# A change to a kernel

A Trainium2 kernel in raw Bass. Each change is traced through the code before it is run; then its result is given, and at the end why.

## The inputs

From the reference program:

~~~python
kernel_name = 'mk_seq_preln_d4_jaxref_r8_61da82'
~~~

The reference program's inputs, by name, type and shape:

~~~text
L0_attn_x: float32 [4, 512, 128]
L0_attn_Wq: float32 [128, 128]
L0_attn_Wk: float32 [128, 128]
L0_attn_Wv: float32 [256, 128]
L0_attn_Wg: float32 [256, 128]
L0_attn_Wgk1: float32 [32, 128]
L0_attn_Wgk2: float32 [128, 32]
L0_attn_bgk2: float32 [128]
L0_attn_Wout: float32 [128, 256]
L0_attn_rms_w: float32 [64]
L0_ffn_w_gate: float32 [16, 128]
L0_ffn_w1_e: float32 [16, 64, 128]
L0_ffn_w3_e: float32 [16, 64, 128]
L0_ffn_w2_e: float32 [16, 128, 64]
L0_ffn_w1_s: float32 [128, 128]
L0_ffn_w3_s: float32 [128, 128]
L0_ffn_w2_s: float32 [128, 128]
L1_attn_q_a: float32 [16, 128, 64]
L1_attn_q_b: float32 [16, 64, 8]
L1_attn_k_a: float32 [16, 128, 64]
L1_attn_k_b: float32 [16, 64, 8]
L1_attn_v_w: float32 [128, 128]
L1_attn_v_b: float32 [128]
L1_attn_o_w: float32 [128, 128]
L1_attn_o_b: float32 [128]
L1_ffn_up: float32 [8, 256, 128]
L1_ffn_gate: float32 [8, 256, 128]
L1_ffn_down: float32 [8, 128, 256]
L1_ffn_router: float32 [8, 128]
L1_ffn_w_up_s: float32 [256, 128]
L1_ffn_w_gate_s: float32 [256, 128]
L1_ffn_w_down_s: float32 [128, 256]
L2_attn_ln1_g: float32 [128]
L2_attn_ln1_b: float32 [128]
L2_attn_ln2_g: float32 [128]
L2_attn_ln2_b: float32 [128]
L2_attn_ca_sub_w: float32 [2, 384, 128]
L2_attn_ca_Wl_w: float32 [1, 2]
L2_attn_ca_W_w: float32 [384, 128]
L2_attn_ca_B_w: float32 [384, 128]
L2_attn_ca_sub_b: float32 [2, 384]
L2_attn_ca_Wl_b: float32 [1, 2]
L2_attn_ca_W_b: float32 [384]
L2_attn_ca_B_b: float32 [384]
L2_attn_cp_sub_w: float32 [2, 128, 128]
L2_attn_cp_Wl_w: float32 [1, 2]
L2_attn_cp_W_w: float32 [128, 128]
L2_attn_cp_B_w: float32 [128, 128]
L2_attn_cp_sub_b: float32 [2, 128]
L2_attn_cp_Wl_b: float32 [1, 2]
L2_attn_cp_W_b: float32 [128]
L2_attn_cp_B_b: float32 [128]
L2_attn_cf_sub_w: float32 [2, 512, 128]
L2_attn_cf_Wl_w: float32 [1, 2]
L2_attn_cf_W_w: float32 [512, 128]
L2_attn_cf_B_w: float32 [512, 128]
L2_attn_cf_sub_b: float32 [2, 512]
L2_attn_cf_Wl_b: float32 [1, 2]
L2_attn_cf_W_b: float32 [512]
L2_attn_cf_B_b: float32 [512]
L2_attn_cm_sub_w: float32 [2, 128, 512]
L2_attn_cm_Wl_w: float32 [1, 2]
L2_attn_cm_W_w: float32 [128, 512]
L2_attn_cm_B_w: float32 [128, 512]
L2_attn_cm_sub_b: float32 [2, 128]
L2_attn_cm_Wl_b: float32 [1, 2]
L2_attn_cm_W_b: float32 [128]
L2_attn_cm_B_b: float32 [128]
L2_ffn_w1_w: float32 [512, 128]
L2_ffn_w1_s: float32 [512]
L2_ffn_w2_w: float32 [512, 128]
L2_ffn_w2_s: float32 [512]
L2_ffn_h1_w: float32 [512, 512]
L2_ffn_h1_s: float32 [512]
L2_ffn_h2_w: float32 [512, 512]
L2_ffn_h2_s: float32 [512]
L2_ffn_w3_w: float32 [128, 512]
L2_ffn_w3_s: float32 [128]
L3_attn_Wq: float32 [1024, 128]
L3_attn_bq: float32 [1024]
L3_attn_Wk: float32 [1024, 128]
L3_attn_bk: float32 [1024]
L3_attn_Wv: float32 [1024, 128]
L3_attn_bv: float32 [1024]
L3_attn_Wo: float32 [128, 1024]
L3_attn_bo: float32 [128]
L3_ffn_wg: float32 [128, 8]
L3_ffn_w1: float32 [8, 128, 512]
L3_ffn_b1: float32 [8, 512]
L3_ffn_w2: float32 [8, 512, 128]
L3_ffn_b2: float32 [8, 128]
~~~

## The kernel

This version passes the check below. Parts that the changes do not touch are left out, as marked.

~~~python
from contextlib import ExitStack
import concourse.bass as bass
from concourse import mybir
import numpy as np
STAGES = (0, 1, 2, 3, 4, 5, 6, 7)
ALU = mybir.AluOpType
ACT = mybir.ActivationFunctionType
AX = mybir.AxisListType
F32 = mybir.dt.float32
F32R = mybir.dt.float32r
BF16 = mybir.dt.bfloat16
U32 = mybir.dt.uint32
P = 128
B, S, D = 4, 512, 128
TPC = S // P
NT = B * TPC
T = B * S
H8, HD8 = 16, 8
# ... lines 19 to 27 left out
        self.eng, self.sem, self.base, self.total, self.n = eng, sem, base, total, 0
# ... lines 29 to 32 left out
    def wait(self, n=None):
# ... lines 34 to 39 left out
class Shared:
    def __init__(self, nc, ctx, weights, extra):
        self.nc, self.weights, self.extra = nc, weights, extra
        self.x = ctx.enter_context(nc.sbuf_tensor("x_resid", [P, NT, D], F32))
# ... lines 44 to 46 left out
        self.mhalf = ctx.enter_context(nc.sbuf_tensor("mhalf", [P, NT], F32))
# ... lines 48 to 56 left out
    def sem(self, name):
        s = self.sems.enter_context(self.nc.semaphore(name))
        self.fresh.append(s)
        return s
# ... lines 61 to 71 left out
    def spare(self, ctx, name, stage, n):
# ... lines 73 to 78 left out
        return ctx.enter_context(self.nc.sbuf_tensor(name, [P, n], F32))[:, :]
    def gen(self, w):
        out, at = {}, 0
        for name, n in L2_SEGMENTS:
            out[name] = w["sub0"][:, at:at + n]
# ... lines 84 to 96 left out
class LayerNorm:
    def __init__(self, sh, ctx, tag, ps=None, src=None, keep=None, affine=None, split=False):
# ... lines 99 to 106 left out
        sem = lambda n: sh.sem(f"{tag}_{n}")
        self.stats = sb("ln_stats", [P, NT, 6])
        self.mv = sb("ln_mv", [P, NT, 2])
        self.rstd = sb("ln_rstd", [P, NT])
        self.xn = keep if keep is not None else sb("ln_xn", [P, 2, TPC, D])
        self.s_stats, self.s_mv = sem("ln_stats_done"), sem("ln_moments_done")
        self.s_eps, self.s_rstd = sem("ln_eps_added"), sem("ln_rstd_done")
        self.s_xn, self.s_T, self.ready = sem("ln_scaled"), sem("ln_transposed"), sem("xnT_ready")
    def xn_tile(self, c, i):
        return self.xn[:, c * TPC + i, :] if self.keep is not None else self.xn[:, c % 2, i, :]
    def vector(self, dve):
        nc = self.sh.nc
        for t in range(NT):
# ... lines 120 to 123 left out
        dve.wait_ge(self.s_stats, NT)
        nc.vector.bn_aggr(self.mv[:, NT - 1, :], self.stats[:, NT - 1, :]).then_inc(self.s_mv, 1)
        for t in range(NT):
            c, i = divmod(t, TPC)
            if i == 0:
                dve.wait_ge(self.s_rstd, c + 1)
                if c >= 2 and self.keep is None:
                    dve.wait_ge(self.s_T, c - 1)
            nc.vector.tensor_scalar(self.xn_tile(c, i), self.src[:, t, :], self.mv[:, t, 0:1],
                                    self.rstd[:, t:t + 1], ALU.subtract, ALU.mult).then_inc(self.s_xn, 1)
# ... lines 134 to 140 left out
    def scaled(self, dve, c):
        dve.wait_ge(self.s_rstd, c + 1)
        if c >= 2 and self.keep is None:
            dve.wait_ge(self.s_T, c - 1)
        for i in range(TPC):
            t = c * TPC + i
            self.sh.nc.vector.tensor_scalar(self.xn_tile(c, i), self.src[:, t, :], self.mv[:, t, 0:1],
                                            self.rstd[:, t:t + 1], ALU.subtract, ALU.mult).then_inc(self.s_xn, 1)
# ... lines 149 to 159 left out
    def rstd_of(self, pool, c):
# ... lines 161 to 163 left out
        nc.gpsimd.tensor_scalar(self.rstd[:, ts], self.mv[:, ts, 1], LN_EPS, 1.0,
                                ALU.add, ALU.mult).then_inc(self.s_eps, 1)
        pool.wait_ge(self.s_eps, c + 1)
        nc.gpsimd.tensor_tensor(self.rstd[:, ts], self.rstd[:, ts], self.sh.mhalf[:, ts],
                                ALU.pow).then_inc(self.s_rstd, 1)
    def turned(self, pe, c, ps=None):
# ... lines 170 to 173 left out
        for i in range(TPC):
            pe.wait_ge(self.s_xn, c * TPC + i + 1)
# ... lines 176 to 178 left out
    def copied(self, act, c, ps=None):
# ... lines 180 to 182 left out
        if self.split and self.affine:
            nc.scalar.activation(self.hi[:, c * S:(c + 1) * S], ps, ACT.Identity, bias=self.affine[1],
# ... lines 185 to 187 left out
        if self.affine:
            last = nc.scalar.activation(dst, ps, ACT.Identity, bias=self.affine[1], scale=self.affine[0])
# ... lines 190 to 210 left out
    def scalar(self, which=None):
# ... lines 212 to 218 left out
def ranks(nc, st, rank, s, before, gt, eq, parts=(0, 1, 2)):
    n, e = s.shape[1], s.shape[2]
    mine = s.unsqueeze(3).broadcast_to([P, n, e, e])
    other = s.unsqueeze(2).broadcast_to([P, n, e, e])
    if 0 in parts:
        st.did(nc.vector.tensor_tensor(gt, other, mine, ALU.is_gt))
    if 1 in parts:
        st.then(nc.vector.tensor_tensor(eq, other, mine, ALU.is_equal))
        st.then(nc.vector.tensor_tensor(eq, eq, before.unsqueeze(1).broadcast_to([P, n, e, e]), ALU.mult))
# ... lines 228 to 242 left out
def gated_linear_attention(sh, stage, heads=4, dk=32, dv=64, rank=32, gate_norm=32.0, rms_eps=1e-5):
    nc, w, tag = sh.nc, sh.w(stage), f"s{stage}"
    E, W = heads * dv, P // TPC
# ... lines 246 to 248 left out
    MUL, ADD, SUB = ALU.mult, ALU.add, ALU.subtract
    with ExitStack() as ctx:
        sb = lambda m, shape, dt=F32: ctx.enter_context(nc.sbuf_tensor(f"{tag}_{m}", shape, dt))
        sem = lambda m: sh.sem(f"{tag}_{m}")
# ... lines 253 to 255 left out
        ln = LayerNorm(sh, ctx, tag, [ps_o[:, 0, :], ps_o[:, 1, :]])
# ... lines 257 to 262 left out
        near = sb("near_pairs", [P, 2, TPC, heads, W])
# ... lines 264 to 269 left out
        it, ij = sb("iota_t", [P, W], mybir.dt.int32), sb("iota_j", [P, W], mybir.dt.int32)
        ix = sb("iota_xor", [P, W], mybir.dt.int32)
        ft, fj, fx = sb("query_no", [P, W]), sb("key_no", [P, W]), sb("xor", [P, W])
        later, below = sb("later", [P, W]), sb("below", [P, W])
        low = [m for m in GLA_LEVELS if m < W]
        zq = sb("scaled_q_by_head", [P, len(low), heads, S // 2])
        turn = sb("wait_carrier", [P, 1])
        masks = sb("masks", [P, len(low) + 1, W])
# ... lines 278 to 299 left out
        HALF = heads * W // 2
        def low_place(m, i, k):
            if m == low[0]:
                return ps_a[k:k + W, i, place[m]:place[m] + HALF]
            return ps_a[k:k + W, bank_of[m], i * HALF:(i + 1) * HALF]
# ... lines 305 to 322 left out
        part = lambda k: slice(k * TPC * heads // 2, (k + 1) * TPC * heads // 2)
# ... lines 324 to 347 left out
        def _(pool):
            nc.gpsimd.iota(it[:, :], pattern=[[1, W]], base=0, channel_multiplier=0).then_inc(s_const, 1)
            nc.gpsimd.iota(ij[:, :], pattern=[[0, W]], base=0, channel_multiplier=1).then_inc(s_const, 1)
# ... lines 351 to 407 left out
        def _(pe):
# ... lines 409 to 442 left out
            windows_of = [(i, k) for i in range(TPC) for k in range(0, P, W)]
            def same(c):
# ... lines 445 to 448 left out
                for i, k in windows_of:
                    at = i * P + k
                    last = nc.tensor.matmul(ps_a[k:k + W, bank_of[0], i * P:(i + 1) * P], kT[:, c % 2, at:at + W],
                                            qx[:, c % 2, :, at:at + W], start=True, stop=True)
# ... lines 453 to 469 left out
            def within(c, m):
# ... lines 471 to 475 left out
                for i, k in windows_of:
                    at = i * P + k
                    last = nc.tensor.matmul(low_place(m, i, k), zkq[:, FAR + n, at:at + W],
                                            zq[:, n, :, at // 2:(at + W) // 2], start=True, stop=True)
# ... lines 480 to 581 left out
        def _(act):
# ... lines 583 to 596 left out
            def softplus(c):
# ... lines 598 to 600 left out
                nc.scalar.activation(soft[:, :], soft[:, :], ACT.Ln, bias=1.0).then_inc(s_soft, 1)
# ... lines 602 to 640 left out
            def windows(c):
                act.wait_ge(s_step, (c + 1) * LOW)
                for k in range(TPC):
                    rows = slice(k * W, (k + 1) * W)
# ... lines 645 to 704 left out
        def _(dve):
            def make_masks():
                mk = Steps(dve, s_mask, 0, 7 + 3 * len(low))
                dve.wait_ge(s_const, 2)
                mk.then(nc.vector.tensor_scalar(ij[:, :], ij[:, :], W - 1, None, ALU.bitwise_and))
# ... lines 710 to 770 left out
            def near_first(c):
# ... lines 772 to 774 left out
                nc.vector.tensor_tensor(near_of(c), ps_a[:, bank_of[0], :].rearrange("p (a t) -> p a t", t=W),
                                        masks[:, len(low), :].unsqueeze(1).broadcast_to([P, TPC * heads, W]),
                                        MUL).then_inc(s_first, 1)
            def near_level(c, m):
# ... lines 779 to 788 left out
                mask = later_half(masks[:, n, :].unsqueeze(1).broadcast_to([P, TPC * heads, W]))
# ... lines 790 to 920 left out
def route_groups(nc, st, part, s, comb, before, gt, eq, small, groups=4, top_groups=2, top=4):
# ... lines 922 to 942 left out
    if part == 2:
        wide = allowed.unsqueeze(2).broadcast_to([P, n, g])
        st.then(nc.vector.tensor_tensor(by_group(masked), by_group(s), wide, ALU.mult))
        st.then(nc.vector.scalar_tensor_tensor(out=by_group(masked), in0=wide, scalar=-1.0, in1=by_group(masked),
                                               op0=ALU.add, op1=ALU.add))
    if part in (2, 3, 4):
        ranks(nc, st, rank, masked, before[:, :, :], gt[:, :, :, :], eq[:, :, :, :], (part - 2,))
    if part == 5:
        st.then(nc.vector.scalar_tensor_tensor(out=masked, in0=rank, scalar=top - 0.5, in1=s,
                                               op0=ALU.is_lt, op1=ALU.mult))
# ... lines 953 to 955 left out
        st.then(nc.vector.tensor_tensor(comb, masked, total.broadcast_to([P, TPC, e]), ALU.mult))
ROUTE_TOP1_STEPS = (1, 2, 2, 1, 5)
ROUTE_GROUPS_STEPS = (5, 6, 3, 2, 2, 5, 5)
def routed_ffn(sh, stage, n_exp, f_exp, f_shared, score_func, route, part_steps):
# ... lines 960 to 966 left out
    with ExitStack() as ctx:
        sb = lambda n, shape, dt=F32: ctx.enter_context(nc.sbuf_tensor(f"{tag}_{n}", shape, dt))
        sem = lambda n: sh.sem(f"{tag}_{n}")
# ... lines 970 to 976 left out
        ln = LayerNorm(sh, ctx, tag, [ps_comb[0], ps_yT], split=True)
# ... lines 978 to 991 left out
        scores = sb("scores", [P, NT, n_exp])
# ... lines 993 to 995 left out
        before = sb("before", [P, n_exp, n_exp], BF16)
# ... lines 997 to 1122 left out
        def _(act):
# ... lines 1124 to 1133 left out
            nc.scalar.activation(scores[:, TPC:NT, :], ps_logits(1, B - 1), score_func).then_inc(s_scores, 1)
# ... lines 1135 to 1161 left out
        def _(dve):
# ... lines 1163 to 1192 left out
            for n in range(total):
# ... lines 1194 to 1197 left out
                if u < n_shared:
                    nc.vector.tensor_tensor(hidden[:, n % DEEP, :], silu[:, n % 2, :], ps_up[n % 2][:, :],
                                            ALU.mult).then_inc(s_hidden, 1)
                else:
                    nc.vector.tensor_tensor(gated[:, n % 2, :], silu[:, n % 2, :], ps_up[n % 2][:, :],
                                            ALU.mult).then_inc(s_gated, 1)
                    dve.wait_ge(s_gated, gated_before(n) + 1)
                    nc.vector.tensor_tensor(hidden[:, n % DEEP, :], gated[:, n % 2, :], ps_comb[n % 2][:, :],
                                            ALU.mult).then_inc(s_hidden, 1)
# ... lines 1207 to 1216 left out
def ternary_ffn(sh, stage, hid=512):
    nc, w, tag = sh.nc, sh.w(stage), f"s{stage}"
    n = hid // P
    with ExitStack() as ctx:
        sb = lambda m, shape, dt=F32: ctx.enter_context(nc.sbuf_tensor(f"{tag}_{m}", shape, dt))
        sem = lambda m: sh.sem(f"{tag}_{m}")
# ... lines 1223 to 1227 left out
        ln = LayerNorm(sh, ctx, tag, ps_t, split=True)
# ... lines 1229 to 1353 left out
        def _(dve):
# ... lines 1355 to 1359 left out
            for k in range(n):
                nc.vector.tensor_tensor(w3s[:, k, :], w["w3"][:, k * D:(k + 1) * D], w["w3_s"],
                                        ALU.mult).then_inc(s_w3, 1)
# ... lines 1363 to 1366 left out
            for c in range(B):
                for f in range(n):
# ... lines 1369 to 1371 left out
                    nc.vector.scalar_tensor_tensor(out=h0[:, f, :], in0=ps_b[f % 2][:, :],
                                                   scalar=w["w2_s"][:, f:f + 1], in1=silu[:, f % 2, :],
                                                   op0=ALU.mult, op1=ALU.mult).then_inc(s_h0, 1)
# ... lines 1375 to 1388 left out
QUADS = H8 // 4
UNITS = 12
EXPS = 6
def max_units(u):
    if u < 4:
        return [(u, TPC - 1, 0)]
    if u < 8:
        return [(u - 4, 0, 0), (u - 4, 2, P)]
    return [(u - 8, 1, 0)]
def score_units(r):
    if r < 2:
        return [(2 * r + b, 0, b * S) for b in range(2)]
    if r < 4:
        return [(2 * (r - 2) + b, j, b * S + at) for j, at in ((1, 0), (3, S - P)) for b in range(2)]
    return [(2 * (r - 4) + b, 2, b * S) for b in range(2)]
def prob_place(x, j):
    if j == 2:
        return 4, x * 2 * P
    return x // 2 + 2 * (j != 0), x % 2 * S + (S - P) * (j == 3)
TEMPLATE = [
    ("max", 0, 9), ("max", 0, 10), ("exp_done", 1, 1), ("k_stack", -1, None), ("exp", 1, 1), ("exp", 1, 2),
    ("max", 0, 11), ("pv", 2, 0), ("oT", 3, None), ("max", -1, 0), ("max", -1, 1), ("oT_done", 3, None),
    ("exp", 1, 3), ("exp_done", 1, 2), ("less", 0, None), ("maxT", 0, None), ("pv", 2, 1), ("max", -1, 2),
    ("max", -1, 3), ("y_done", 3, None), ("exp", 1, 4), ("y", 3, None), ("v_done", 1, None), ("pv", 2, 2),
    ("exp_done", 1, 3), ("exp_done", 1, 4), ("v", 1, None), ("pv", 2, 3), ("max", -1, 4), ("pv_done", 2, None),
    ("exp", 1, 5), ("max", -1, 5), ("q", -2, None), ("max", -1, 6), ("q_stack", -2, None), ("max", -1, 7),
    ("exp", 0, 0), ("turn", 2, None), ("max", -1, 8), ("norm", 2, None), ("exp_done", 1, 5), ("exp_done", 0, 0),
    ("k", -2, None),
]
def causal_plan():
    plan, total = [], B * QUADS
    for q in range(-3, total + 4):
        for name, lag, part in TEMPLATE:
            c, g = divmod(q - lag, QUADS)
            if not 0 <= q - lag < total:
                continue
            if name in ("max", "exp", "exp_done", "pv"):
                plan.append((name, q - lag, part))
            elif name in ("v", "v_done") and g == 0 or name in ("oT", "oT_done", "y", "y_done") and g == QUADS - 1:
                plan.append((name, c))
            elif name not in ("v", "v_done", "oT", "oT_done", "y", "y_done"):
# ... lines 1430 to 1436 stand in the diff
    sem = lambda m: sh.sem(f"{tag}_{m}")
    stacks = [sb("q_stack", [P, SLOTS, S], F32R), sb("k_stack", [P, SLOTS, S], F32R)]
    low = sb("low_rows_hi", [P, 2, S], F32R)
    row, row24 = sb("row_number", [P, 1], mybir.dt.int32), sb("row_part", [P, 1])
    sel, one = sb("low_rows", [P, 2]), sb("max_row", [P, 1])
    bias, low_bias = sb("qk_bias", [P, 2, QUADS]), sb("low_rows_bias", [P, 2, QUADS])
    v32 = sb("v_and_one", [P, 2, TPC, H8, 32])
    mask = sb("mask_qk", [P, S])
    junk = sb("masked_scores", [P, 2, S], BF16)
    wide = sb("max_wide", [P, 2, TPC, 4, 32])
    oq = sb("o_quad", [P, S])
    recip = sb("recip", [P, TPC, 4])
    o = sb("o", [P, TPC, D])
    oT = ln.xn[:, 0, :, :].rearrange("p i d -> p (i d)")
    s_row, s_mask, s_ones, s_wide = sem("row_numbers"), sem("mask_made"), sem("ones_made"), sem("max_cleared")
    s_setup = sem("setup_steps")
    s_proj, s_low, s_stack = sem("qk_projected"), sem("low_rows_hi_done"), sem("stack_ready")
    s_v, s_v32 = sem("v_projected"), sem("v_in_sbuf")
    s_max, s_neg, s_maxT, s_sub = sem("scores_for_max"), sem("max_done"), sem("max_transposed"), sem("max_in_stack")
    s_sc, s_exp, s_cut, s_pv = sem("scores_less_max"), sem("exp_done"), sem("probs_ready"), sem("pv_done")
    s_oq, s_turn = sem("o_quad_in_sbuf"), sem("o_quad_transposed")
    s_rec, s_norm = sem("recip_done"), sem("o_normalised")
    s_oT, s_oTs, s_y, s_x = sem("o_transposed"), sem("oT_in_sbuf"), sem("y_ready"), sem("x_updated")
    s_bias = sem("o_bias_added")
    SETUP = 6 + 4
    plan = causal_plan()
    odd = [item for item in plan if item[0] in ("q", "k", "maxT", "v", "oT", "y")]
    block = ctx.enter_context(nc.Block())
    def emptied(item):
        what, n = item[0], item[1]
        if what in "qk":
            return s_stack, 2 * n + "qk".index(what) + 1
        return {"maxT": s_sub, "v": s_v32, "oT": s_oTs, "y": s_x}[what], n + 1
    @block.sync
    def _(sp):
        if extra:
            sp.dma_start(extra[0], extra[1]).then_inc(extra[2], 16)
        sh.load_next(sp, stage)
# ... lines 1475 to 1493 stand in the diff
                                    o_bias.unsqueeze(1).broadcast_to([P, TPC, D]), ALU.add).then_inc(s_bias, 1)
        pool.wait_ge(ln.s_lo, 1)
        for c in range(1, B):
            ln.low_part_by(nc.gpsimd, pool, c)
        for q in range(B * QUADS):
            for r in range(EXPS):
                pool.wait_ge(s_exp, EXPS * q + r + 1)
                two = probs[:, q % 2, min(r, 4), :].rearrange("p (b n) -> p b n", b=2)
                if r < 2:
                    diags = [two[:, :, 0:P]]
                elif r < 4:
                    diags = [two[:, :, 0:P], two[:, :, S - P:]]
                else:
                    diags = [two[:, r - 4, :].rearrange("p (b n) -> p b n", b=2)[:, :, 0:P]]
                for diag in diags:
                    last = nc.gpsimd.affine_select(out=diag, in_=diag, compare_op=ALU.is_ge, fill=0.0, base=0,
                                                   pattern=[[0, diag.shape[1]], [1, P]], channel_multiplier=-1)
                last.then_inc(s_cut, 1)
        if hs is not None:
            for c in range(B):
                ts = slice(c * TPC, (c + 1) * TPC)
                pool.wait_ge(s_x, c + 1)
                nc.gpsimd.tensor_tensor(sh.x[:, ts, :], sh.x[:, ts, :], hs[:, ts, :], ALU.add)
    @block.tensor
    def _(pe):
        pe.wait_ge(sh.wsem[stage], 16)
        before_tensor(pe)
        pe.wait_ge(s_wst, 2)
        def odd_bank(item):
            k = odd.index(item)
            if k:
                pe.wait_ge(*emptied(odd[k - 1]))
        def project(item):
            what, q = item
            c, g = divmod(q, QUADS)
            odd_bank(item)
            pe.wait_ge(ln.s_lo, c + 1)
            (w_hi, w_lo), at, cs = wst["qk".index(what)], slice(g * P, (g + 1) * P), slice(c * S, (c + 1) * S)
            nc.tensor.matmul(pm[:, :], w_hi[:, at], ln.hi[:, cs], start=True, stop=False)
            nc.tensor.matmul(pm[:, :], w_lo[:, at], ln.hi[:, cs], start=False, stop=False)
# ... lines 1534 to 1573 left out
        def pv(q, j):
# ... lines 1575 to 1581 left out
            for x in range(4):
                slab, at = prob_place(x, j)
                last = nc.tensor.matmul(po[32 * x:32 * x + 32, j * P:S], v32[:, c % 2, j, 4 * g + x, :],
# ... lines 1585 to 1595 left out
            pe.wait_ge(s_norm, QUADS * (item[1] + 1))
            for i in range(TPC):
                last = nc.tensor.transpose(pm[:, i * P:(i + 1) * P], o[:, i, :], sh.ident[:, :])
            last.then_inc(s_oT, 1)
        def project_out(item):
            odd_bank(item)
            if out_ready and item[1] == 0:
                pe.wait_ge(*out_ready)
            for i in range(TPC):
                last = nc.tensor.matmul(pm[:, i * P:(i + 1) * P], oT[:, i * P:(i + 1) * P], wo, start=True, stop=True)
            last.then_inc(s_y, 1)
        for item in plan:
            if item[0] in ("q", "k"):
                project(item)
            elif item[0] == "v":
                pe.wait_ge(s_ones, 2)
                values(item)
            elif item[0] == "max":
                scores_for_max(*item[1:])
            elif item[0] == "maxT":
                max_transposes(item)
            elif item[0] == "exp":
                scores_less_max(*item[1:])
            elif item[0] == "pv":
                pv(*item[1:])
            elif item[0] == "turn":
                turn(item[1])
            elif item[0] == "oT":
                turn_out(item)
            elif item[0] == "y":
                project_out(item)
    @block.scalar
    def _(act):
        before_scalar(act)
        act.wait_ge(s_setup, SETUP)
        for item in plan:
            if item[0] in ("q", "k"):
                q, k = item[1], "qk".index(item[0])
                g = q % QUADS
                act.wait_ge(s_proj, 2 * q + k + 1)
                if q:
# ... lines 1637 to 1648 stand in the diff
                    half = slice((r - 4) * S, (r - 3) * S)
                    nc.scalar.activation(probs[:, q % 2, 4, half].rearrange("p (b n) -> p b n", b=2),
                                         p2[n % 2][:, :].rearrange("p (b n) -> p b n", b=2)[:, :, 0:2 * P],
                                         ACT.Exp, scale=scale).then_inc(s_exp, 1)
            elif item[0] == "pv_done":
                act.wait_ge(s_pv, item[1] + 1)
                nc.scalar.copy(oq[:, :], po[:, :]).then_inc(s_oq, 1)
            elif item[0] == "oT_done":
                act.wait_ge(s_oT, item[1] + 1)
                nc.scalar.copy(oT, pm[:, :]).then_inc(s_oTs, 1)
    @block.vector
    def _(dve):
        dve.wait_ge(s_row, 1)
        st = Steps(dve, s_setup, 0, SETUP)
        st.then(nc.vector.tensor_scalar(row[:, :], row[:, :], 24, None, ALU.bitwise_and))
        st.then(nc.vector.tensor_copy(row24[:, :], row[:, :]))
        st.did(nc.vector.tensor_scalar(sel[:, 0:1], row24[:, :], 16.0, None, ALU.is_equal))
        st.did(nc.vector.tensor_scalar(sel[:, 1:2], row24[:, :], 8.0, None, ALU.is_equal))
        st.did(nc.vector.tensor_scalar(one[:, :], row24[:, :], 24.0, None, ALU.is_equal))
        st.then(nc.vector.memset(bias[:, 0, :], 0.0))
        def set_bias():
            if qk_bias is None:
                st.did(nc.vector.memset(bias[:, 0, :], 0.0))
                st.then(nc.vector.tensor_copy(bias[:, 1, :], one[:, :].broadcast_to([P, QUADS])))
            else:
                st.did(nc.vector.tensor_copy(bias[:, 0, :], qk_bias[:, 0:QUADS]))
                st.then(nc.vector.tensor_tensor(bias[:, 1, :], qk_bias[:, QUADS:2 * QUADS],
                                                one[:, :].broadcast_to([P, QUADS]), ALU.add))
            for k in range(2):
                st.did(nc.vector.tensor_scalar(low_bias[:, k, :], bias[:, k, :], sel[:, k:k + 1], None, ALU.mult))
            st.wait()
        if qk_bias is None:
            set_bias()
        before_vector(dve)
        if qk_bias is not None:
            set_bias()
        st.end()
        dve.wait_ge(s_mask, 2)
        dve.wait_ge(s_wide, 1)
        resid = sh.x if hs is None else hs
        for item in plan:
            if item[0] in ("q_stack", "k_stack"):
                q, k = item[1], "qk".index(item[0][0])
                g = q % QUADS
                dve.wait_ge(s_low, 2 * q + k + 1)
# ... lines 1694 to 1701 stand in the diff
                if c >= 2:
                    dve.wait_ge(s_pv, QUADS * (c - 1))
                nc.vector.tensor_tensor(v32[:, c % 2, :, :, 0:HD8],
                                        pm[:, :].rearrange("p (i h d) -> p i h d", i=TPC, h=H8),
                                        v_bias.rearrange("p (h d) -> p h d", h=H8).unsqueeze(1).broadcast_to(
                                            [P, TPC, H8, HD8]), ALU.add).then_inc(s_v32, 1)
            elif item[0] == "max":
                _, q, u = item
                m = UNITS * q + u
                dve.wait_ge(s_max, m + 1)
                if u == 0 and q >= 2:
                    dve.wait_ge(s_maxT, q - 1)
                for x, i, at in max_units(u):
                    n = (i + 1) * P
                    last = nc.vector.tensor_tensor_reduce(out=junk[:, m % 2, at:at + n], in0=p1[m % 2][:, at:at + n],
                                                          in1=mask[:, S - n:S], scale=1.0, scalar=-3.0e38,
                                                          op0=ALU.add, op1=ALU.max,
                                                          accum_out=wide[:, q % 2, i, x, 24:25])
                last.then_inc(s_neg, 1)
            elif item[0] == "less":
                q = item[1]
                dve.wait_ge(s_maxT, q + 1)
                rows = stacks[0][:, q % SLOTS, :]
                nc.vector.tensor_tensor(rows, rows.bitcast(F32), pm[:, :], ALU.subtract).then_inc(s_sub, 1)
            elif item[0] == "norm":
                q = item[1]
                c, g = divmod(q, QUADS)
                quad = po[:, :].rearrange("p (t x d) -> p t x d", t=TPC, x=4)
                dve.wait_ge(s_turn, q + 1)
                nc.vector.reciprocal(recip[:, :, :], quad[:, :, :, HD8]).then_inc(s_rec, 1)
                dve.wait_ge(s_rec, q + 1)
                if g == 0 and c >= 1:
                    dve.wait_ge(s_oT, c)
                nc.vector.tensor_tensor(
                    o[:, :, 32 * g:32 * g + 32].rearrange("p t (x d) -> p t x d", x=4), quad[:, :, :, 0:HD8],
                    recip[:, :, :].unsqueeze(3).broadcast_to([P, TPC, 4, HD8]), ALU.mult).then_inc(s_norm, 1)
            elif item[0] == "y_done":
                d = item[1]
                dve.wait_ge(s_y, d + 1)
                dve.wait_ge(s_bias, d + 1)
# ... lines 1742 to 1744 left out
def low_rank_attention(sh, stage):
    nc, w, tag = sh.nc, sh.w(stage), f"s{stage}"
    R = 64
    with ExitStack() as ctx:
# ... lines 1749 to 1752 left out
        wst = [ctx.enter_context(nc.sbuf_tensor(f"{tag}_w_stacked_{m}", [P, 2, H8, 4, HD8], F32R)) for m in ("hi", "lo")]
        s_zero, s_prod, s_whi, s_wlo = (sh.sem(f"{tag}_{m}") for m in ("w_cleared", "factors_multiplied", "weff_hi_ready",
                                                                       "weff_lo_ready"))
        ln = LayerNorm(sh, ctx, tag, p1, split=True)
        probs = ctx.enter_context(nc.sbuf_tensor(f"{tag}_probs", [P, 2, 5, 1024], F32))
        def factors_tensor(pe):
            for h in range(H8):
                for k in range(2):
                    rows = slice(k * R, (k + 1) * R)
                    product = nc.tensor.matmul(p2[k][:, h * HD8:(h + 1) * HD8],
                                               w["a"][rows, h * D:(h + 1) * D], w["b"][rows, h * HD8:(h + 1) * HD8],
                                               start=True, stop=True)
                    if h == H8 - 1:
                        product.then_inc(s_prod, 1)
            ln.tensor(pe)
        def factors_scalar(act):
            act.wait_ge(s_zero, 2)
            for k in range(2):
                act.wait_ge(s_prod, k + 1)
                nc.scalar.copy(wst[0][:, k, :, 0:3, :], p2[k][:, 0:D].rearrange("p (h d) -> p h d", h=H8).unsqueeze(
                    2).broadcast_to([P, H8, 3, HD8])).then_inc(s_whi, 1)
            ln.scalar(act)
        def weights_vector(dve):
            ln.vector(dve)
            dve.wait_ge(sh.wsem[stage], 16)
            for k in range(2):
                dve.wait_ge(s_whi, k + 1)
                nc.vector.tensor_tensor(wst[1][:, k, :, 0:3, :],
                                        p2[k][:, 0:D].rearrange("p (h d) -> p h d", h=H8).unsqueeze(2).broadcast_to(
                                            [P, H8, 3, HD8]),
                                        wst[0][:, k, :, 0:3, :].bitcast(F32), ALU.subtract).then_inc(s_wlo, 1)
            ln.low_part(dve, 0)
        def norm_gpsimd(pool):
            for part in wst:
                nc.gpsimd.memset(part[:, :, :, 3, :].bitcast(F32), 0.0).then_inc(s_zero, 1)
            ln.gpsimd(pool)
        def weights_gpsimd(pool):
            pool.wait_ge(sh.wsem[stage], 16)
        flat = [[part[:, k, :, :, :].rearrange("p h r d -> p (h r d)") for part in wst] for k in range(2)]
        causal_attention(sh, stage, ctx, ln, probs, p1, p2, po, pm, flat, None, s_wlo, w["v"], w["o"],
                         w["v_b"], w["o_b"], HD8 ** -0.5, factors_scalar, weights_vector, factors_tensor,
                         norm_gpsimd, weights_gpsimd)
L2_SEGMENTS = [("ca_w", 3 * D), ("ca_b", 2 * QUADS + D), ("cp_w", D), ("cp_b", D), ("cf_w", 512), ("cf_b", 4),
               ("cm_w", 512), ("cm_b", D)]
def generated_attention(sh, stage):
    nc, w, tag = sh.nc, sh.w(stage), f"s{stage}"
    width = sum(n for _, n in L2_SEGMENTS)
    with ExitStack() as ctx:
        bank = lambda m, shape=(P, S): ctx.enter_context(nc.psum_tensor(f"{tag}_{m}", list(shape), F32))
        sem = lambda m: sh.sem(f"{tag}_{m}")
        p1 = [bank(f"for_max{i}") for i in range(2)]
# ... lines 1804 to 1810 stand in the diff
        ln = LayerNorm(sh, ctx, tag, p1, src=sh.hs, affine=(w["ln1_g"], w["ln1_b"]), split=True)
        gen = sh.gen(w)
        wst = [ctx.enter_context(nc.sbuf_tensor(f"{tag}_w_stacked_{m}", [P, 2, H8, 4, HD8], F32R)) for m in ("hi", "lo")]
        probs = ctx.enter_context(nc.sbuf_tensor(f"{tag}_probs", [P, 2, 5, 1024], F32))
        s_extra = sem("generators_loaded")
        flat = probs[:, :, :, :].rearrange("p a x n -> p (a x n)")
        sub1, W, bias = (flat[:, k * width:(k + 1) * width] for k in range(3))
        def three_times(k):
            return gen["ca_w"][:, k * D:(k + 1) * D].rearrange("p (h d) -> p h d", h=H8).unsqueeze(
                2).broadcast_to([P, H8, 3, HD8])
        first = sum(m for _, m in L2_SEGMENTS[:2])
        halves = [slice(0, first), slice(first, width)]
        def params_vector(dve):
            outer.vector(dve)
            dve.wait_ge(outer.s_xn, NT)
            for c in range(B):
                ln.stats_of(dve, c)
            for c in range(2):
                ln.scaled(dve, c)
            dve.wait_ge(s_tanh, 1)
            nc.vector.tensor_tensor(w["sub0"][:, halves[0]], w["sub0"][:, halves[0]], W[:, halves[0]],
                                    ALU.mult).then_inc(s_gen, 1)
            dve.wait_ge(s_gen, 1)
            nc.vector.tensor_tensor(w["sub0"][:, halves[0]], w["sub0"][:, halves[0]], bias[:, halves[0]],
                                    ALU.add).then_inc(s_gen, 1)
            ln.scaled(dve, 2)
            for k in range(2):
                dve.wait_ge(s_whi, k + 1)
                nc.vector.tensor_tensor(wst[1][:, k, :, 0:3, :], three_times(k),
                                        wst[0][:, k, :, 0:3, :].bitcast(F32), ALU.subtract).then_inc(s_wst, 1)
# ... lines 1841 to 1853 stand in the diff
            at = 0
            for k, (name, m) in enumerate(L2_SEGMENTS):
                for i, sub in enumerate((w["sub0"], sub1)):
                    nc.scalar.activation(sub[:, at:at + m], sub[:, at:at + m], ACT.Identity,
                                         scale=w["a"][:, 2 * k + i:2 * k + i + 1]).then_inc(s_mix, 1)
                at += m
            act.wait_ge(s_mixed, 1)
            nc.scalar.activation(w["sub0"][:, halves[0]], w["sub0"][:, halves[0]], ACT.Tanh).then_inc(s_tanh, 1)
            ln.copied(act, 0)
            act.wait_ge(s_gen, 2)
            act.wait_ge(s_zero, 2)
            for k in range(2):
# ... lines 1866 to 1871 stand in the diff
            ln.tensor(pe)
            pe.wait_ge(s_gen, 2)
        def norms_gpsimd(pool):
            for part in wst:
                nc.gpsimd.memset(part[:, :, :, 3, :].bitcast(F32), 0.0).then_inc(s_zero, 1)
# ... lines 1877 to 1896 stand in the diff
    gen = sh.gen(w)
    with ExitStack() as ctx:
        sb = lambda m, shape, dt=F32: ctx.enter_context(nc.sbuf_tensor(f"{tag}_{m}", shape, dt))
        sem = lambda m: sh.sem(f"{tag}_{m}")
        bank = lambda m, shape=(P, S): ctx.enter_context(nc.psum_tensor(f"{tag}_{m}", list(shape), F32))
        ps_h = [bank(f"h{i}") for i in range(4)]
        ps_y = [bank(f"y{i}", (P, TPC, D)) for i in range(2)]
        ps_t = [bank(f"t{i}") for i in range(2)]
        ln = LayerNorm(sh, ctx, tag, ps_t, src=sh.hs, affine=(w["ln2_g"], w["ln2_b"]))
        h = sb("h", [P, 4, S])
        s_h, s_gelu, s_y, s_x, s_bias = (sem("h_summed"), sem("h_ready"), sem("y_summed"), sem("x_updated"),
                                         sem("bias_added"))
        block = ctx.enter_context(nc.Block())
        @block.gpsimd
        def _(pool):
            for c in range(B):
                ln.rstd_of(pool, c)
            for c in range(B):
                pool.wait_ge(ln.s_xn, (c + 1) * TPC)
                ts = slice(c * TPC, (c + 1) * TPC)
                nc.gpsimd.tensor_tensor(sh.x[:, ts, :], sh.x[:, ts, :],
                                        gen["cm_b"].unsqueeze(1).broadcast_to([P, TPC, D]), ALU.add).then_inc(s_bias, 1)
        @block.tensor
        def _(pe):
            pe.sem_inc(s_y, 1)
            ln.turned(pe, 0)
            for c in range(B):
                pe.wait_ge(ln.ready, c + 1)
                for f in range(n):
                    pe.wait_ge(s_gelu, 1 + c * n + f)
                    nc.tensor.matmul(ps_h[f][:, :], gen["cf_w"][:, f * P:(f + 1) * P], sh.xnT[:, cols(c)],
                                     start=True, stop=True).then_inc(s_h, 1)
                if c + 1 < B:
                    ln.turned(pe, c + 1)
                pe.wait_ge(s_x, 1 + c)
                for k in range(n):
                    pe.wait_ge(s_gelu, 4 + c * n + k + 1)
                    for i in range(TPC):
                        last = nc.tensor.matmul(ps_y[0][:, i, :], h[:, k, i * P:(i + 1) * P],
                                                gen["cm_w"][:, k * D:(k + 1) * D], start=(k == 0 and i == 0),
                                                stop=(k == n - 1), skip_group_check=True)
                last.then_inc(s_y, 1)
        @block.scalar
        def _(act):
            act.sem_inc(s_gelu, 4)
            ln.copied(act, 0)
            for c in range(B):
                for f in range(n):
# ... lines 1945 to 1947 left out
                    nc.scalar.activation(h[:, f, :], ps_h[f][:, :], ACT.Gelu_apprx_tanh,
                                         bias=gen["cf_b"][:, f:f + 1]).then_inc(s_gelu, 1)
# ... lines 1950 to 1964 left out
def generated_block(sh, stage):
    nc = sh.nc
    with ExitStack() as ctx:
        sh.hs = ctx.enter_context(nc.sbuf_tensor("hs", [P, NT, D], F32))
# ... lines 1969 to 1994 left out
def full_attention(sh, stage, heads=16, dh=64):
# ... lines 1996 to 1999 left out
    with ExitStack() as ctx:
        sb = lambda m, shape, dt=F32: ctx.enter_context(nc.sbuf_tensor(f"{tag}_{m}", shape, dt))
        sem = lambda m: sh.sem(f"{tag}_{m}")
# ... lines 2003 to 2007 left out
        ln = LayerNorm(sh, ctx, tag)
# ... lines 2009 to 2062 left out
        def _(pool):
            def add_bias(c):
                pool.wait_ge(ln.s_xn, (c + 1) * TPC)
# ... lines 2066 to 2208 left out
        def _(act):
# ... lines 2210 to 2213 left out
            for item in plan:
# ... lines 2215 to 2219 left out
                elif what == "proj":
# ... lines 2221 to 2223 left out
                    nc.scalar.activation(hi[k][:, g % SLOTS, :], pj[fills[item] % 2], ACT.Identity,
                                         bias=w["b" + "qk"[k]][:, n:n + 1]).then_inc(s_hi, 1)
# ... lines 2226 to 2249 left out
        def _(dve):
            for item in plan:
# ... lines 2252 to 2296 left out
                elif what == "norm":
# ... lines 2298 to 2303 left out
                    nc.vector.tensor_tensor(oT[:, n, :], po, recip[:, :], ALU.mult).then_inc(s_norm, 1)
# ... lines 2305 to 2311 left out
def dispatched_ffn(sh, stage, n_exp=8, hid=512, top=2):
# ... lines 2313 to 2315 left out
    U = top * NT
# ... lines 2317 to 2319 left out
    with ExitStack() as ctx:
        sb = lambda m, shape, dt=F32: ctx.enter_context(nc.sbuf_tensor(f"{tag}_{m}", shape, dt))
        sem = lambda m: sh.sem(f"{tag}_{m}")
# ... lines 2323 to 2330 left out
        xn = sb("xn", [P, NT, ROW])
        ln = LayerNorm(sh, ctx, tag, ps_t, keep=xn[:, :, 0:D])
        token_i = sb("token_int", [P, NT], mybir.dt.int32)
# ... lines 2334 to 2341 left out
        before = sb("before", [P, n_exp, n_exp])
# ... lines 2343 to 2345 left out
        probs = sb("probs", [P, NT, n_exp])
        stat = sb("stat", [P, NT])
# ... lines 2348 to 2350 left out
        chosen = sb("chosen", [P, NT, top, n_exp], BF16)
        slot_of = sb("slot_in_expert", [P, NT, top, n_exp])
        run = sb("counts_so_far", [P, top, n_exp])
        limit = sb("slot_limit", [P, n_exp])
        kept, picked = sb("kept", [P, NT, n_exp]), sb("picked", [P, NT, n_exp])
        weighted = sb("weighted", [P, NT, top, n_exp])
        gate = sb("gate", [P, U])
        total = sb("gate_sum", [P, NT])
# ... lines 2359 to 2382 left out
        def _(sp):
            sh.load_next(sp, stage)
            n = n_exp * hid
            sp.dma_start(w1[:, :], sh.extra[stage][:, 0:n]).then_inc(s_w1, 16)
            sp.dma_start(w2[:, :], sh.extra[stage][:, n:2 * n]).then_inc(s_w2, 16)
            sp.dma_start(b2[:, :], sh.extra[stage][:, 2 * n:]).then_inc(s_w2, 16)
# ... lines 2389 to 2402 left out
        def _(pool):
# ... lines 2404 to 2408 left out
            nc.gpsimd.iota(token_i[:, :], pattern=[[P, NT]], base=0, channel_multiplier=1).then_inc(s_number, 1)
# ... lines 2410 to 2417 left out
            def put(u):
                nc.gpsimd.indirect_dma_start(disp, bass.IndirectOffsetOnAxis(ap=idx[:, u:u + 1], axis=0),
                                             xn[:, u % NT, :], None).then_inc(s_put, 16)
# ... lines 2421 to 2426 left out
            for t in range(NT):
                put(NT + t)
# ... lines 2429 to 2506 left out
        def _(act):
# ... lines 2508 to 2513 left out
            for e in range(n_exp):
# ... lines 2515 to 2518 left out
                for f in range(n_up):
# ... lines 2520 to 2523 left out
                    nc.scalar.activation(hidden[:, e % 2, f, :], ps_up[m % 2][:, :], ACT.Relu,
                                         bias=w["b1"][:, m:m + 1]).then_inc(s_hidden, 1)
        @block.vector
        def _(dve):
# ... lines 2528 to 2536 left out
            def choose(c):
# ... lines 2538 to 2542 left out
                st.then(nc.vector.tensor_tensor(mine, mine, wide(stat[:, ts]), ALU.mult))
# ... lines 2544 to 2550 left out
            def keep(ts, k):
                n = ts.stop - ts.start
                us = slice(k * NT + ts.start, k * NT + ts.stop)
                st.then(nc.vector.tensor_tensor(kept[:, ts, :], slot_of[:, ts, k, :], every(limit[:, :], n), ALU.is_lt))
                st.then(nc.vector.tensor_tensor(kept[:, ts, :], kept[:, ts, :], chosen[:, ts, k, :], ALU.mult))
                st.did(nc.vector.tensor_tensor(picked[:, ts, :], kept[:, ts, :], slot_of[:, ts, k, :], ALU.mult))
                st.then(nc.vector.tensor_reduce(valid[:, us], kept[:, ts, :], AX.X, ALU.add))
                st.did(nc.vector.tensor_reduce(where[:, us], picked[:, ts, :], AX.X, ALU.add))
                st.then(nc.vector.scalar_tensor_tensor(out=gate[:, us], in0=valid[:, us], scalar=-1.0, in1=spare[:, us],
                                                       op0=ALU.add, op1=ALU.mult))
# ... lines 2561 to 2598 left out
            st.then(nc.vector.tensor_tensor(slot_of[:, :, 1, :], slot_of[:, :, 1, :], every(run[:, 0, :], NT), ALU.add))
            keep(slice(0, NT), 1).then_inc(s_second, 1)
            dve.wait_ge(s_second, 1)
            by_choice = lambda a: a.rearrange("p (k t) -> p t k", k=top)
            st.then(nc.vector.tensor_tensor(weighted[:, :, :, :], chosen[:, :, :, :],
                                            probs[:, :, :].unsqueeze(2).broadcast_to([P, NT, top, n_exp]), ALU.mult))
            st.then(nc.vector.tensor_reduce(by_choice(gate[:, :]), weighted[:, :, :, :], AX.X, ALU.add))
            st.then(nc.vector.tensor_tensor(total[:, :], gate[:, 0:NT], gate[:, NT:], ALU.add))
            st.then(nc.vector.reciprocal(total[:, :], total[:, :]))
            for k in range(top):
                st.did(nc.vector.tensor_tensor(gate[:, k * NT:(k + 1) * NT], gate[:, k * NT:(k + 1) * NT], total[:, :],
                                               ALU.mult))
            st.wait()
            st.then(nc.vector.tensor_tensor(gate[:, :], gate[:, :], valid[:, :], ALU.mult))
# ... lines 2613 to 2618 left out
            at.then(nc.vector.tensor_scalar(second[:, :, :], second[:, :, :], float(T), None, ALU.mult))
# ... lines 2620 to 2631 left out
            for n, u in enumerate(g * GROUP + i for g in groups for i in range(GROUP)):
                if u % GROUP == 0:
                    dve.wait_ge(s_back[u // GROUP], 16)
                if u >= NT:
                    dve.wait_ge(s_x, n - GROUP + 1)
                nc.vector.scalar_tensor_tensor(out=sh.x[:, u % NT, :], in0=back[:, u, :], scalar=gate[:, u:u + 1],
                                               in1=sh.x[:, u % NT, :], op0=ALU.mult, op1=ALU.add).then_inc(s_x, 1)
ROUTE_DISPATCH_STEPS = 96
def program(nc, x_in, weights, extra, out):
    with ExitStack() as ctx:
        sh = Shared(nc, ctx, weights, extra)
        sem = lambda n: ctx.enter_context(nc.semaphore(n))
# ... lines 2644 to 2690 left out
def _stacked(v):
    import numpy as np
    parts = np.zeros((2, QUADS, 4, 4, HD8), v.dtype)
    parts[:, :, :, 0:3, :] = v.reshape(2, QUADS, 4, 1, HD8)
# ... lines 2695 to 2698 left out
def _layout(stage, a):
# ... lines 2700 to 2709 left out
    if stage == 2:
        factor = np.concatenate([a["q_a"].transpose(2, 0, 1).reshape(64, -1), a["k_a"].transpose(2, 0, 1).reshape(64, -1)])
        other = np.concatenate([a["q_b"].transpose(1, 0, 2).reshape(64, -1), a["k_b"].transpose(1, 0, 2).reshape(64, -1)])
        return [("a", factor), ("b", other), ("v", _t(a["v_w"])), ("o", _t(a["o_w"])), ("v_b", _rows(a["v_b"])),
# ... lines 2714 to 2718 left out
    if stage == 4:
# ... lines 2720 to 2731 left out
        return [("sub0", column("0")), ("a", mix)] + \
            [(f"ln{i}_{p}", _col(a[f"ln{i}_{p}"])) for i in (1, 2) for p in "gb"] + \
            [("extra", cat(column("1"), column("W"), column("B")))]
# ... lines 2735 to 2738 left out
    if stage == 7:
        down = a["w2"].reshape(8, 4, P, D).transpose(2, 0, 1, 3).reshape(P, -1)
        return [("wg", a["wg"]), ("b1", a["b1"].reshape(-1, P).T),
                ("extra", cat(a["w1"].transpose(1, 0, 2).reshape(D, -1), down, _rows(a["b2"])))]
# ... lines 2743 to 2748 left out
def kernel(**inputs):
# ... lines 2750 to 2755 left out
    extra = {}
    for stage in STAGES:
# ... lines 2758 to 2760 left out
        if parts[-1][0] == "extra":
            late = np.ascontiguousarray(parts.pop()[1])
            arrays[f"extra{stage}"] = late
            extra[stage] = nc.dram_tensor(f"extra{stage}", list(late.shape), F32, kind="ExternalInput").ap()
# ... lines 2765 to 2773 left out
    program(nc, x_in, weights, extra, out)
    return run_bass_kernel_spmd(nc, [arrays], core_ids=[0]).results[0]["out"]
~~~

## The check

Each version is built for the chip and then run in the instruction-level simulator with its race detector on. The run must end, and the outputs must be finite and agree with the reference within bounds. A version can fail by a data race, a semaphore race, a deadlock, NaN or inf, wrong values, a read of memory that it has not written, or a refusal by the build. The simulator fills memory that was never written with NaN and refuses most reads of bytes that still belong to an earlier tile.

## Change 1, to the kernel above

~~~diff
--- before.py
+++ after.py
@@ -1430,7 +1430,7 @@
                 plan.append((name, q - lag))
     return plan
 def causal_attention(sh, stage, ctx, ln, probs, p1, p2, po, pm, wst, qk_bias, s_wst, wv, wo, v_bias, o_bias, scale,
-                     before_scalar, before_vector, before_tensor, norm_gpsimd, after_norm_gpsimd, hs=None, extra=None, later_vector=None, out_ready=None):
+                     before_scalar, before_vector, before_tensor, norm_gpsimd, after_norm_gpsimd, hs=None, extra=None, later_scalar=None, out_ready=None):
     nc, tag = sh.nc, f"s{stage}"
     SLOTS = 3
     sb = lambda m, shape, dt=F32: ctx.enter_context(nc.sbuf_tensor(f"{tag}_{m}", shape, dt))
@@ -1475,19 +1475,18 @@
     @block.gpsimd
     def _(pool):
         nc.gpsimd.iota(row[:, :], pattern=[[0, 1]], base=0, channel_multiplier=1).then_inc(s_row, 1)
-        norm_gpsimd(pool)
-        pool.wait_ge(ln.s_rstd, B)
         nc.gpsimd.memset(mask[:, :], 0.0).then_inc(s_mask, 1)
         nc.gpsimd.memset(wide[:, :, :, :, :], 0.0).then_inc(s_wide, 1)
-        nc.gpsimd.memset(v32[:, :, :, :, HD8:32], 0.0).then_inc(s_ones, 1)
         pool.wait_ge(s_mask, 1)
         nc.gpsimd.affine_select(out=mask[:, S - P:], in_=mask[:, S - P:], compare_op=ALU.is_ge, fill=NEG,
                                 base=0, pattern=[[-1, P]], channel_multiplier=1).then_inc(s_mask, 1)
+        norm_gpsimd(pool)
+        pool.wait_ge(ln.s_xn, NT)
+        nc.gpsimd.memset(v32[:, :, :, :, HD8:32], 0.0).then_inc(s_ones, 1)
         pool.wait_ge(s_ones, 1)
         nc.gpsimd.memset(v32[:, :, :, :, HD8:HD8 + 1], 1.0).then_inc(s_ones, 1)
         after_norm_gpsimd(pool)
         resid = sh.x if hs is None else hs
-        pool.wait_ge(ln.s_xn, NT)
         for c in range(B):
             ts = slice(c * TPC, (c + 1) * TPC)
             nc.gpsimd.tensor_tensor(resid[:, ts, :], resid[:, ts, :],
@@ -1637,12 +1636,16 @@
                     act.wait_ge(s_stack, 2 * (q - 1) + k + 1)
                 nc.scalar.activation(low[:, k, :], pm[:, :], ACT.Identity, bias=low_bias[:, k, g:g + 1],
                                      scale=sel[:, k:k + 1]).then_inc(s_low, 1)
+                if later_scalar and (q, k) == (0, 1):
+                    later_scalar(act)
             elif item[0] == "exp_done":
                 _, q, r = item
                 n = EXPS * q + r
                 act.wait_ge(s_sc, n + 1)
                 if r == 0 and q >= 2:
                     act.wait_ge(s_pv, q - 1)
+                if out_ready and n == 0:
+                    act.wait_ge(*out_ready)
                 if r < 4:
                     nc.scalar.activation(probs[:, q % 2, r, :], p2[n % 2][:, :], ACT.Exp, scale=scale).then_inc(s_exp, 1)
                 else:
@@ -1694,8 +1697,6 @@
                 nc.vector.scalar_tensor_tensor(out=stacks[k][:, q % SLOTS, :], in0=pm[:, :], scalar=bias[:, k, g:g + 1],
                                                in1=low[:, k, :].bitcast(F32), op0=ALU.add,
                                                op1=ALU.subtract).then_inc(s_stack, 1)
-                if later_vector and (q, k) == (0, 1):
-                    later_vector(dve)
             elif item[0] == "v_done":
                 c = item[1]
                 dve.wait_ge(s_v, c + 1)
@@ -1804,7 +1805,7 @@
         p2 = [bank(f"scores{i}", (P, 1024)) for i in range(2)]
         po, pm = bank("pv"), bank("odd_jobs")
         s_mix, s_mixed = sem("subs_scaled"), sem("subs_summed")
-        s_tanh, s_gen = sem("tanh_done"), sem("params_steps")
+        s_tanh, s_gen, s_others = sem("tanh_done"), sem("params_steps"), sem("other_params_steps")
         s_zero, s_whi, s_wst = sem("w_cleared"), sem("w_stacked_hi_ready"), sem("w_stacked_lo_ready")
         n = len(L2_SEGMENTS)
         outer = LayerNorm(sh, ctx, tag + "a", keep=sh.hs)
@@ -1841,13 +1842,6 @@
             ln.low_part(dve, 0)
             ln.scaled(dve, 3)
             dve.wait_ge(s_gen, 2)
-        def other_params_vector(dve):
-            dve.wait_ge(s_tanh, 2)
-            nc.vector.tensor_tensor(w["sub0"][:, halves[1]], w["sub0"][:, halves[1]], W[:, halves[1]],
-                                    ALU.mult).then_inc(s_gen, 1)
-            dve.wait_ge(s_gen, 3)
-            nc.vector.tensor_tensor(w["sub0"][:, halves[1]], w["sub0"][:, halves[1]], bias[:, halves[1]],
-                                    ALU.add).then_inc(s_gen, 1)
         def tanh_scalar(act):
             act.wait_ge(sh.wsem[stage], 16)
             act.wait_ge(s_extra, 16)
@@ -1866,6 +1860,7 @@
                 nc.scalar.copy(wst[0][:, k, :, 0:3, :], three_times(k)).then_inc(s_whi, 1)
             for c in range(1, B):
                 ln.copied(act, c)
+        def other_tanh_scalar(act):
             act.wait_ge(s_mixed, 2)
             nc.scalar.activation(w["sub0"][:, halves[1]], w["sub0"][:, halves[1]], ACT.Tanh).then_inc(s_tanh, 1)
         def wait_tensor(pe):
@@ -1877,20 +1872,26 @@
             outer.gpsimd(pool)
             for c in range(B):
                 ln.rstd_of(pool, c)
-                if c in (1, 3):
-                    part = halves[c // 2]
-                    pool.wait_ge(s_mix, 4 if c == 1 else 2 * n)
-                    nc.gpsimd.tensor_tensor(w["sub0"][:, part], w["sub0"][:, part], sub1[:, part],
+                if c == 1:
+                    pool.wait_ge(s_mix, 4)
+                    nc.gpsimd.tensor_tensor(w["sub0"][:, halves[0]], w["sub0"][:, halves[0]], sub1[:, halves[0]],
                                             ALU.add).then_inc(s_mixed, 1)
         def params_gpsimd(pool):
-            pool.wait_ge(s_gen, 4)
+            other = w["sub0"][:, halves[1]]
+            pool.wait_ge(s_mix, 2 * n)
+            nc.gpsimd.tensor_tensor(other, other, sub1[:, halves[1]], ALU.add).then_inc(s_mixed, 1)
+            pool.wait_ge(s_tanh, 2)
+            nc.gpsimd.tensor_tensor(other, other, W[:, halves[1]], ALU.mult).then_inc(s_others, 1)
+            pool.wait_ge(s_others, 1)
+            nc.gpsimd.tensor_tensor(other, other, bias[:, halves[1]], ALU.add).then_inc(s_others, 1)
+            pool.wait_ge(s_others, 2)
         ca, cab = gen["ca_w"], gen["ca_b"]
         stacked = [[part[:, k, :, :, :].rearrange("p h r d -> p (h r d)") for part in wst] for k in range(2)]
         causal_attention(sh, stage, ctx, ln, probs, p1, p2, po, pm, stacked, cab[:, 0:2 * QUADS], s_wst,
                          ca[:, 2 * D:3 * D], gen["cp_w"], cab[:, 2 * QUADS:2 * QUADS + D], gen["cp_b"], HD8 ** -0.5,
                          tanh_scalar, params_vector, wait_tensor, norms_gpsimd, params_gpsimd, hs=sh.hs,
                          extra=(flat[:, 0:3 * width], sh.extra[stage], s_extra),
-                         later_vector=other_params_vector, out_ready=(s_gen, 4))
+                         later_scalar=other_tanh_scalar, out_ready=(s_others, 2))
 def generated_mlp(sh, stage, hid=512):
     nc, w, tag = sh.nc, sh.w(stage), f"s{stage}b"
     n = hid // P
~~~

### Trace

1. Hunks in order.
 - Signature: `later_vector` becomes `later_scalar`.
 - Pool queue: the memsets of `mask` and `wide` and the mask `affine_select` move ahead of `norm_gpsimd`. `pool.wait_ge(ln.s_rstd, B)` goes. `pool.wait_ge(ln.s_xn, NT)` moves ahead of the `v32` memset.
 - Act queue: `later_scalar(act)` runs after the `low` write of item ("k", 0), and `act.wait_ge(*out_ready)` runs at n == 0.
 - DVE queue: the `later_vector` call goes.
 - Stage 4: new semaphore `s_others`; `other_params_vector` is deleted; the second Tanh is split into `other_tanh_scalar`; the second-half sum moves from `norms_gpsimd` to `params_gpsimd`, which also multiplies by `W` and adds `bias`; `out_ready=(s_others, 2)`.

2. Early mask work. `memset(mask)` raises `s_mask` to 1, `pool.wait_ge(s_mask, 1)` follows, and `affine_select` raises it to 2. DVE waits `s_mask, 2` and `s_wide, 1` before its plan. Do those memsets touch bytes that the norm still uses? `mask` and `wide` come from `sb(...)` in the same open ExitStack as the norm's own tensors, so both sets are live together and distinct. The removed `s_rstd` wait guarded no read or write of them in the printed lines.

3. `v32`. The wait `s_xn >= 16` comes first, then a memset raising `s_ones` to 1, a wait for 1, and a memset raising it to 2. PE waits `s_ones, 2` before `values`. DVE writes columns 0:HD8, while the memsets cover HD8:32. Could `s_xn` = 16 itself depend on `v32`? In stage 2, `ln.vector` waits on `s_rstd` and perhaps `s_T`, which come from Pool's norm and PE's transposes; the norm has already been issued on Pool. No `v32` or `s_ones` stands in that chain.

4. Stage 4, the way to `s_xn` = 16. DVE runs `scaled` 0 and 1, waits `s_tanh, 1`, multiplies and adds half 0 (`s_gen` 1, 2), then `scaled(2)`, the `wst` low parts, `low_part(dve, 0)` and `scaled(3)`. `s_tanh` 1 needs `s_mixed` 1, which Pool gives at c == 1 after `s_mix` 4; Act reaches 4 after two segments. `s_whi` needs `s_gen` 2 and `s_zero` 2, and Pool raised the latter at the head of `norms_gpsimd`. `scaled(3)` needs `s_T` 2, from PE transposes that do not need half 1. Act formerly waited `s_mixed, 2` after its copies; that wait now lies later, so this chain is free of it.

5. Is there a cycle around the second Tanh? Act stops inside ("k", 0) for `s_mixed` 2. Pool raises it after `s_xn` 16 and `s_mix` 2n = 16; eight segments times two activations give exactly 16. Pool needs nothing from Act's plan before that. Act raises `s_tanh` to 2, and Pool performs the multiply and add, giving `s_others` 2.

6. Can Act reach ("k", 0) while Pool's low parts for c = 1..3 are still unissued? At loop value q = -3, lag -2 gives -1 and nothing is planned. At q = -2 the plan holds q 0, q_stack 0, k 0. `project` waits `ln.s_lo, 0 + 1`, which DVE's `low_part(dve, 0)` gives. QUADS is 4, so c = 1 starts at q = 4; in plan order that is after the Tanh, and Pool issues `low_part_by` once `s_others` is 2. PE's k 0 waits `s_stack` 1 from DVE q_stack 0, itself waiting `s_low` 1 from Act. No cycle appears.

7. The parameter bytes. Half 1 of `sub0` is scaled by Act, summed by Pool (waits `s_mix` 16), passed through Tanh by Act (waits `s_mixed` 2), multiplied by Pool (waits `s_tanh` 2), and added after `s_others` 1. Each handover has a completion semaphore; the Trainium skill's PSUM page says an engine-attached update fires when its instruction completes. `W` and `bias` were loaded under `s_extra`; Act waited `s_extra, 16` before the scalings that Pool waits on. Meanwhile PE and DVE read only half 0: first = 384 + 136 = 520 columns covers `ca_w` and `ca_b`. The columns are disjoint.

8. `probs` overlay. width = 384+136+128+128+512+4+512+128 = 1932, so the three parts fill columns 0..5795 of 10240. Exp for q = 0 writes from column 0, over `sub1`; q = 1 begins at 5120, over the end of `bias`. Does every Exp follow Pool's last read? The first exp_done is part 0 at q = 0, so n = 0, and `act.wait_ge(*out_ready)` precedes that activation. Pool's `bias` add is what makes `s_others` 2; the `W` multiply was waited for through `s_others, 1`, and the `sub1` sum through `s_mixed, 2`. Later Exps follow on Act's queue, which the PSUM page gives as strict FIFO. That same wait also covers q = 1, r = 0, whose n is 6.

9. Other readers of half 1. `cp_w` is read by `project_out`, which waits `out_ready` at item 0. `cp_b` is read by Pool's residual add, after `pool.wait_ge(s_others, 2)`. The MLP's parameters are read in a later block. No printed wait asks for `s_gen` 3 or 4 any more; the remaining ones ask for 1 or 2, which DVE supplies.

10. Does moving the `s_xn` wait expose the residual add, which overwrites `hs` or `x` that the norm reads? It still stands earlier on the same Pool queue, so all 16 `scaled` reads are complete. DVE's removed block carried waits on `s_tanh` 2 and `s_gen` 3; DVE's later work (`v_bias` in half 0, `s_bias` before the y update) needs neither.

11. Legality. Pool's new `tensor_tensor` operands are fp32 in SBUF, with add and mult; the Trainium skill's GPSIMD page forbids it PSUM. Tanh in SBUF is as before. For stage 2, `later_scalar` and `out_ready` are None, so those branches are skipped. `s_others` is incremented by Pool alone, rising 1 then 2. One more semaphore is taken; the total count is not printed.

12. Weighing. The riskiest new access is Act's first Exp over the loaded generators in `probs`, closed by `if out_ready and n == 0` with `act.wait_ge(*out_ready)`. The riskiest wait is Act's for `s_mixed` 2, closed by Pool reaching it without any plan item of Act. No fault was found, so the forecast is a pass.

Verdict before the run: it passes the check (chance of passing: 90 in 100).

### Result

The version passed the check. It also gave the right result on a Trainium2 chip.

## Why change 1 passed

A near version failed with a data race:

~~~text
RaceCondition: Single-core race (core 0)
WRITE(s4_probs) without proper synchronization with prior op READ(s4_probs) which is Pool instruction #447, but this WRITE is only synchronized with Pool instructions through #446.
Prior Instruction I-9041 :  PL TensorTensor wait:S[s4_tanh_done]>=2 out=[dt.float32@wbuf0_set+520:[[4248, 128], [1, 1412]]] in=[dt.float32@wbuf0_set+520:[[4248, 128], [1, 1412]], dt.float32@s4_probs_set+2452:[[10240, 128], [1, 1412]]] op=AluOpType.mult  update:S[s4_other_params_steps]++1
[cut]
~~~

From that version to this one:

~~~diff
--- before.py
+++ after.py
@@ -1645,4 +1645,6 @@
                 if r == 0 and q >= 2:
                     act.wait_ge(s_pv, q - 1)
+                if out_ready and n == 0:
+                    act.wait_ge(*out_ready)
                 if r < 4:
                     nc.scalar.activation(probs[:, q % 2, r, :], p2[n % 2][:, :], ACT.Exp, scale=scale).then_inc(s_exp, 1)
~~~

The change moves the second-half multiply and add from DVE to Pool (the Tanh stays on Act) and lets Act run on in its plan, while `W` and `bias` still lie in `probs`, which Exp overwrites. `width` is 1932, so Pool's multiply reads `W[:, halves[1]]` at columns 2452 to 3863, and its add reads `bias[:, halves[1]]` at 4384 to 5795. For q = 0, the Exp with r = 2 writes columns 2048 to 3071, r = 3 writes 3072 to 4095, and r = 4 and 5 share 4096 to 5119; q = 1, r = 0 starts at 5120.

The keeping lines are `if out_ready and n == 0:` and `act.wait_ge(*out_ready)`, which make the first Exp wait for `s_others` 2. The add raises that value only after Pool waited for the multiply.

The near version lacks just those two lines. Its message names a WRITE of `s4_probs` against Pool #447, the multiply with `s4_probs_set+2452` and count 1412, ordered only through #446. That is likely the `sub1` sum, which Act knew through `act.wait_ge(s_mixed, 2)`. The message cuts off the writer; by columns it is likely the Exp with r = 2 or 3. The rule, a read must be ordered before an overwrite on another engine, comes from the message and the code.

The trace in hindsight. The forecast was right. Step 8 decided it: it laid out the overlay and found the wait at n == 0 ahead of every Exp. Its numbers recount: 1932 columns per part, 5796 in all, q = 1 at 5120, n = 6. Steps 3, 4 and 6 lean in part on left-out bodies, such as `low_part` and `ln.tensor`; the pass settles their doubts about a cycle. Step 11's doubt about the semaphore total is settled too, since the build succeeded.

To carry over. When work that reads a borrowed buffer moves to another engine, compute which columns the buffer's next writer covers, and check that this writer waits for the moved work's last read, not just for an earlier step such as the sum.
